# A change to a kernel

A Trainium2 kernel in raw Bass. Each change is traced through the code before it is run; then its result is given, and at the end why.

## The inputs

The reference program's inputs, by name, type and shape:

~~~text
L0_attn_x: float32 [8, 512, 512]
L0_attn_w_attn: float32 [512, 1536]
L0_attn_b_attn: float32 [1536]
L0_attn_w_proj: float32 [512, 512]
L0_attn_b_proj: float32 [512]
L0_ffn_w_fc: float32 [2048, 512]
L0_ffn_w_proj: float32 [512, 2048]
~~~

## The kernel

This version passes the check below. Parts that the changes do not touch are left out, as marked.

~~~python
import numpy as np
from contextlib import ExitStack
import concourse.bass as bass
from concourse import mybir
BATCHES, T, E, HEADS = 8, 512, 512, 16
HD = E // HEADS
F = 4 * E
PARTS = 128
TB = T // PARTS
EC = E // PARTS
FC = F // PARTS
VW = 2 * HD + 1
# ... lines 13 to 16 left out
P_LIFT = 12 * float(np.log(2.0))
BIAS_UP = 16.0
ATTN_SCALE = float(E) ** -0.5
PROJ_K = ATTN_SCALE / S_UP
P_UP = 1.0 / (PROJ_K * BIAS_UP)
# ... lines 22 to 44 left out
def general_plan(prev, here, nxt, setup):
# ... lines 46 to 55 left out
    if here:
        for name, n in (("v", 0), ("oT", 0), ("oT", 1), ("proj", 0), ("oT", 2), ("proj", 1), ("oT", 3),
                        ("proj", 2), ("proj", 3), ("v", 1), ("x2T", 0), ("v", 2), ("x2T", 1), ("v", 3),
                        ("x2T", 2), ("x2T", 3)):
# ... lines 60 to 66 left out
AFTER_O = N_USUAL - 1 - general_plan(True, True, True, False)["oT", 3]
# ... lines 68 to 82 left out
    return N_USUAL * j + (N_FIRST + N_SETUP - N_USUAL)
def general_bank(j, k):
    at = general_base(j) if isinstance(j, int) else N_FIRST + N_SETUP
    return (at + k) % 3
assert N_USUAL % 3 == 0 and len(FIRST_MAX) + PAIRS_BEFORE == EARLY
def need(eng, semaphore, count):
    if not isinstance(count, int) or count > 0:
        eng.wait_ge(semaphore, count)
def build(nc, x, w_attn, b_attn, w_proj, b_proj, w_fc, w_down, rope, out):
    f32, f16, bf16 = mybir.dt.float32, mybir.dt.float16, mybir.dt.bfloat16
    ALU = mybir.AluOpType
    ACT = mybir.ActivationFunctionType
    AX = mybir.AxisListType
    HI, LO = 0, 1
    x_v = x.rearrange("(r p) e -> p r e", p=PARTS)
    out_v = out.rearrange("(r p) e -> r p e", p=PARTS)
    with ExitStack() as ctx:
        def sb(name, shape, dt):
            return ctx.enter_context(nc.sbuf_tensor(name, shape, dt))
        def sem(name):
            return ctx.enter_context(nc.semaphore(name))
        wa = sb("wa", [PARTS, 2, EC, 3 * E], f16)
        wp = sb("wp", [PARTS, 2, EC, E], f16)
        t1T = sb("t1T", [PARTS, EC, F], f16)
# ... lines 107 to 113 stand in the diff
        ones32 = sb("ones32", [PARTS, PARTS], f32)
        ident32 = sb("ident32", [PARTS, PARTS], f32)
        ident16 = sb("ident16", [PARTS, PARTS], f16)
        identb = sb("identb", [PARTS, PARTS], bf16)
        mask_b = sb("mask_b", [PARTS, PARTS], bf16)
        mask_rows = sb("mask_rows", [PARTS, T], f32)
        mhalf = sb("mhalf", [PARTS, TB], f32)
        qk = sb("qk", [PARTS, 2, HEADS, T], f16)
        v_sb = sb("v_sb", [PARTS, TB, HEADS, VW], f16)
        qkn = sb("qkn", [PARTS, 2, 4, T], f16)
        hT = sb("hT", [PARTS, 2, FC, T], f16)
        xT = sb("xT", [PARTS, 2, EC, T], f16)
        x2T = sb("x2T", [PARTS, 2, EC, T], f16)
        xo = sb("xo", [PARTS, TB, E], f32)
        xn = sb("xn", [PARTS, 2, E], f32)
        x1 = sb("x1", [PARTS, TB, E], f32)
        probs = sb("probs", [PARTS, 2, 2, 1280], f16)
        acc = sb("acc", [PARTS, T], f32)
        acc_add = sb("acc_add", [PARTS, T], f32)
# ... lines 133 to 136 left out
        m_half = sb("m_half", [HEADS * TB, 2, PARTS], f16)
# ... lines 138 to 148 left out
        gs = sb("gs", [PARTS, 2 * EC], f32)
# ... lines 150 to 155 left out
        PIECES = EC
        len_piece = FC * E // PIECES
        stage = hT[:, :, :, :].rearrange("p a c t -> p (a c t)").bitcast(f32)
        wa_in = stage[:, 0:EC * 3 * E].rearrange("p (c n) -> p c n", c=EC)
        y_sb = stage[:, 0:2 * E].rearrange("p (r e) -> p r e", r=2)
        xres = stage[:, 2 * E:6 * E].rearrange("p (b e) -> p b e", b=TB)
        oT = hT[:, 1, 8:12, :].rearrange("p c t -> p (c t)").rearrange(
            "p (r a c t) -> p r a c t", r=2, a=2, c=EC)
        temp = qk[:, :, :, :].rearrange("p a h t -> p (a h t)").bitcast(f32)
# ... lines 165 to 171 stand in the diff
        below = acc[:, :].bitcast(f16).rearrange("p (r e) -> p r e", r=2)
        unused_out = x2T[:, 0, :, :].rearrange("p c t -> p (c t)")
        score = [ctx.enter_context(nc.psum_tensor(f"score{i}", [PARTS, 512], f32)) for i in range(3)]
        gen = [ctx.enter_context(nc.psum_tensor(f"gen{i}", [PARTS, 512], f32)) for i in range(3)]
        pv = ctx.enter_context(nc.psum_tensor("pv", [PARTS, 512], f32))
        down = ctx.enter_context(nc.psum_tensor("down", [PARTS, 512], f32))
        SQ_STEPS = 3 * FC
        H_SUM, H_SQ = 264, 268
        x_in, xres_in = sem("x_in"), sem("xres_in")
        wv_in, wp_in, rope_in, rows_in = sem("wv_in"), sem("wp_in"), sem("rope_in"), sem("rows_in")
        wqk_in = [sem(f"wqk_in{c}") for c in range(EC)]
        wfc_in, wdown_in = ([sem(f"{n}{i}") for i in range(PIECES)] for n in ("wfc_in", "wdown_in"))
        stacked = [sem(f"stacked{g}") for g in range(4)]
        shift_rows = sem("shift_rows")
        stored = [sem(f"stored{i}") for i in range(2)]
        consts, rows_zero, ident_copy, k_rows = (
            sem(n) for n in ("consts", "rows_zero", "ident_copy", "k_rows"))
# ... lines 189 to 194 stand in the diff
        c_full, c_ready = sem("c_full"), sem("c_ready")
        g_full, g_drained = sem("g_full"), sem("g_drained")
        s_full, s_drained = sem("s_full"), sem("s_drained")
        pv_full, pv_drained = sem("pv_full"), sem("pv_drained")
        down_full, down_drained = sem("down_full"), sem("down_drained")
        hsum_full, hsq_full = sem("hsum_full"), sem("hsq_full")
        xn_ready, xT_hi, v_hi, qk_hi, h_full, exp_full = (
            sem(n) for n in ("xn_ready", "xT_hi", "v_hi", "qk_hi", "h_full", "exp_full"))
        gelu_done = sem("gelu_done")
        oT_hi, y_copied, xb_ready, xn2_ready, x2T_hi, fin_ready = (
            sem(n) for n in ("oT_hi", "y_copied", "xb_ready", "xn2_ready", "x2T_hi", "fin_ready"))
        m_neg, m_hi, o_sums, o_recip, o_ready, x1_ready = (
            sem(n) for n in ("m_neg", "m_hi", "o_sums", "o_recip", "o_ready", "x1_ready"))
        bn_done = [sem(f"bn_done{i}") for i in range(4)]
        mv_done = [sem(f"mv_done{i}") for i in range(4)]
        ln_terms = [sem(f"ln_terms{i}") for i in range(4)]
        h_step, h_terms = sem("h_step"), sem("h_terms")
        ln_pow = [sem(f"ln_pow{i}") for i in range(4)]
        ln_ready = [sem(f"ln_ready{i}") for i in range(4)]
        sq_step, out_ready = sem("sq_step"), sem("out_ready")
        signs = down[:, :].bitcast(f16)
# ... lines 216 to 222 left out
        last = [(BATCHES - 1, True, True, False, False), (BATCHES, True, False, False, False)]
# ... lines 224 to 232 left out
        def _(sp):
            sp.dma_start(xo[:, :, :], x_v[:, 0:TB, :]).then_inc(x_in, 16)
            wa_v = w_attn.rearrange("(c p) n -> p c n", p=PARTS)
            sp.dma_start(rope_sb.unsqueeze(1), rope.partition_broadcast(PARTS)).then_inc(rope_in, 16)
            sp.dma_start(wa_in[:, :, 2 * E:3 * E], wa_v[:, :, 2 * E:3 * E]).then_inc(wv_in, 16)
            for c in range(EC):
# ... lines 239 to 256 stand in the diff
                G, g0 = general_plan(prev, here, nxt, setup), general_base(j)
                S, s0 = score_plan(here, nxt), score_base(j)
                if nxt and here:
                    row = TB * (j + 1) if isinstance(j, int) else sp.snap(TB * (j + 1))
                    need(sp, xn_ready, TB * (j + 1))
                    if not setup:
                        sp.wait_ge(g_full, g0 - AFTER_O)
                    sp.dma_start(xo[:, :, :], x_v[:, bass.ds(row, TB), :]).then_inc(x_in, 16)
                def load_down(i):
                    sp.wait_ge(tern_ready, FC // PIECES * (i + 1))
                    sp.dma_start(stage[:, len_piece * i:len_piece * (i + 1)], w_down[PARTS * i:PARTS * (i + 1), :]
# ... lines 268 to 271 left out
                if here:
                    sp.wait_ge(g_drained, g0 + G["shift", 0] + 1)
                    for half in (HI, LO):
                        sp.dma_start(qk[96 + half:97 + half, 0, :, :].rearrange("o h (b t) -> o (h b) t", b=TB),
# ... lines 276 to 278 left out
                def store(tb):
                    row = TB * (j - 1) + tb if isinstance(j, int) else sp.snap(TB * (j - 1) + tb)
                    sp.wait_ge(out_ready, TB * (j - 1) + tb + 1)
                    sp.dma_start(out_v[bass.ds(row, 1), :, :].rearrange("r p e -> p (r e)"), xn[:, tb % 2, :]
                                 ).then_inc(stored[tb % 2], 16)
                def stack(g):
                    if here:
                        n = max(4 * g + 3, max(h for h, what in QK_AT.items() if what[0] == g) + 2)
                        sp.wait_ge(s_full, s0 + S["scores", n] + 3)
                    else:
                        sp.wait_ge(g_drained, g0 + G["qk", (g, 1)] + 1)
                    for i in range(4):
                        src = qkn[HD * i:HD * (i + 1), g % 2, :, :]
                        head = qk[:, :, 4 * g + i, :]
                        sp.dma_start(head[0:32, :, :], src[:, 1:3, :]).then_inc(stacked[g], 16)
                        sp.dma_start(head[32:64, :, :], src[:, 0:3:2, :]).then_inc(stacked[g], 16)
                        sp.dma_start(head[64:96, :, :], src[:, 1:4:2, :]).then_inc(stacked[g], 16)
                for g in range(4):
                    if g == 3 and here:
                        if prev:
                            sp.wait_ge(down_full, TB * j)
                        if setup:
                            sp.wait_ge(tern_ready, 2 * FC)
                        row = TB * j if isinstance(j, int) else sp.snap(TB * j)
                        sp.dma_start(xres, x_v[:, bass.ds(row, TB), :]).then_inc(xres_in, 16)
# ... lines 304 to 308 left out
            run(sp, iteration)
            for half in stored:
                sp.wait_ge(half, 16 * 2 * BATCHES)
        @block.tensor
        def _(pe):
# ... lines 314 to 324 stand in the diff
                    pe.wait_ge(sign_drained, PAIRS)
                nc.tensor.matmul(down[:, m:m + 1], ones32[:, :], gt[:, m:m + 1], start=True, stop=True
                                 ).then_inc(g_total, 1)
            def sign_turn(pair):
                if pair:
                    pe.wait_ge(sign_drained, pair)
                pe.wait_ge(tern_ready, 2 * pair + 2)
                for k in range(2):
                    for c in range(EC):
                        at = E * k + PARTS * c
                        mm = nc.tensor.transpose(signs[:, at:at + PARTS], t16[:, k, PARTS * c:PARTS * (c + 1)],
                                                 ident16[:, :])
                mm.then_inc(sign_full, 1)
            def iteration(j, prev, here, nxt, setup):
                G, g0 = general_plan(prev, here, nxt, setup), general_base(j)
                S, s0 = score_plan(here, nxt), score_base(j)
                def claim(name, n):
                    k = G[name, n]
                    need(pe, g_drained, g0 + k - 2)
                    return gen[general_bank(j, k)]
# ... lines 345 to 349 left out
                def turn(bank, block):
                    for c in range(EC):
                        mm = nc.tensor.transpose(bank[:, PARTS * c:PARTS * (c + 1)], block(c), ident32[:, :])
                    return mm
                def products(bank, pairs, start=True, stop=True):
                    for n, (a, b) in enumerate(pairs):
                        mm = nc.tensor.matmul(bank[:, :], a, b, start=(start and n == 0),
                                              stop=(stop and n == len(pairs) - 1))
                    return mm
                def up(u):
                    bank = claim("up", u)
                    cols = slice(PARTS * u, PARTS * (u + 1))
                    products(bank, [(t1T[:, c, cols], x2T[:, HI, c, :]) for c in range(EC)], stop=False)
                    if u == 0:
                        pe.wait_ge(g_drained, g0)
                    products(bank, [(t1T[:, c, cols], x2T[:, LO, c, :]) for c in range(EC)], start=False
                             ).then_inc(g_full, 1)
                def hidden_sums(u):
                    drained("up", u)
                    for half in (HI, LO):
                        for tb in range(TB):
                            first, final = u == 0 and half == HI, u == FC - 1 and half == LO
                            mm = nc.tensor.matmul(pv[:, H_SUM + tb:H_SUM + tb + 1],
                                                  hT[:, half, u, PARTS * tb:PARTS * (tb + 1)], ones16[:, 0:1],
                                                  start=first and tb == 0, stop=final, skip_group_check=True)
                    if u == FC - 1:
                        mm.then_inc(hsum_full, 1)
                def square_sums():
                    pe.wait_ge(sq_step, SQ_STEPS * j if here else SQ_STEPS * (j - 1) + FC - 1)
                    for tb in range(TB):
                        mm = nc.tensor.matmul(pv[:, H_SQ + tb:H_SQ + tb + 1], acc[:, PARTS * tb:PARTS * (tb + 1)],
                                              ones32[:, 0:1], start=True, stop=True)
                    mm.then_inc(hsq_full, 1)
                def ffn_down(tb, part):
# ... lines 384 to 387 left out
                    for u in range(4 * part, 4 * part + 4):
                        for half in (HI, LO):
                            mm = nc.tensor.matmul(down[:, :], hT[:, half, u, PARTS * tb:PARTS * (tb + 1)], t2T[:, u, :],
                                                  start=(u == 0 and half == HI), stop=(u == FC - 1 and half == LO))
                    if part == 3:
                        mm.then_inc(down_full, 1)
                def max_pass(u, ahead=0, in_general=False):
                    if u % 4 == 0:
                        pe.wait_ge(stacked[u // 4], 192 * (j + ahead + 1))
                    for i, tbs in enumerate(((3,), (0, 2), (1,))):
                        if in_general:
                            bank = claim("next max", 3 * u + i)
# ... lines 400 to 402 left out
                        for tb in tbs:
                            n = PARTS * (tb + 1)
                            mm = nc.tensor.matmul(bank[:, at:at + n], qk[0:96, 0, u, PARTS * tb:PARTS * (tb + 1)],
# ... lines 406 to 408 left out
                        mm.then_inc(g_full if in_general else s_full, 1)
                def scores(h):
# ... lines 411 to 417 left out
                    nc.tensor.matmul(bank[:, :].rearrange("p (b t) -> p b t", b=TB), identb[:, :],
                                     mask_b[:, :].unsqueeze(1).to_broadcast([PARTS, TB, PARTS]),
                                     start=True, stop=False, skip_group_check=True)
                    for s in range(TB):
                        mm = part(bank, PARTS * s, s, PARTS * s, PARTS * (s + 1), False)
                    mm.then_inc(s_full, 1)
                    bank = claim_score(("scores", h), 1)
                    part(bank, 0, 0, PARTS, T, True)
                    part(bank, 384, 2, 3 * PARTS, T, False).then_inc(s_full, 1)
                    bank = claim_score(("scores", h), 2)
                    part(bank, 0, 1, 2 * PARTS, T, True).then_inc(s_full, 1)
                def weigh(h):
# ... lines 430 to 433 left out
                    for tb in range(TB):
                        for s in range(tb + 1):
                            for half in (HI, LO):
                                at = block_at(s, tb)
                                mm = nc.tensor.matmul(pv[:, VW * tb:VW * (tb + 1)],
                                                      probs[:, h % 2, half, at:at + PARTS], v_sb[:, s, h, :],
                                                      start=(s == 0 and half == HI), stop=(s == tb and half == LO))
                    mm.then_inc(pv_full, 1)
                def x_turn(tb):
                    pe.wait_ge(xn_ready, TB * (j + 1) + tb + 1)
                    bank = claim("xT", tb)
                    turn(bank, lambda c: xn[:, tb % 2, PARTS * c:PARTS * (c + 1)]).then_inc(g_full, 1)
                def values(tb):
                    if not here and tb == 0:
                        drained("xT", 3)
                    bank = claim("v", tb)
# ... lines 450 to 456 stand in the diff
                        drained("xT", 3)
                    bank = claim("qk", (g, which))
                    cols = slice(E * which + PARTS * g, E * which + PARTS * (g + 1))
                    products(bank, [(wa[:, a, c, cols], xT[:, b, c, :]) for c in range(EC)
                                    for a, b in ((HI, HI), (HI, LO), (LO, HI))]).then_inc(g_full, 1)
                def o_turn(tb):
                    if tb == 0:
                        pe.wait_ge(o_ready, HEADS * (j + 1))
                    bank = claim("oT", tb)
                    turn(bank, lambda c: xo[:, tb, PARTS * c:PARTS * (c + 1)]).then_inc(g_full, 1)
# ... lines 467 to 476 stand in the diff
                def x2_turn(tb):
                    pe.wait_ge(xn2_ready, TB * j + tb + 1)
                    bank = claim("x2T", tb)
                    turn(bank, lambda c: xn[:, tb % 2, PARTS * c:PARTS * (c + 1)]).then_inc(g_full, 1)
                for u in range(FC):
                    if here and u == SHIFT_AT:
                        pe.wait_ge(s_drained, s0 + S["max", HEADS - 1] + 3)
                        bank = claim("shift", 0)
# ... lines 485 to 504 left out
                if here:
                    scores(0)
                if prev:
                    ffn_down(0, 2)
                    ffn_down(0, 3)
# ... lines 510 to 519 stand in the diff
                        if not here and QK_AT[h] == (0, 0):
                            bias_columns()
                        if not here and h in FIRST_MAX:
# ... lines 523 to 528 stand in the diff
                            ffn_down(tb, part)
                    if here:
                        if h + 1 < HEADS:
                            scores(h + 1)
                        elif nxt:
                            values(0)
# ... lines 535 to 547 left out
                if here:
# ... lines 549 to 558 left out
                    if setup:
                        pe.wait_ge(sign_drained, 2 * PAIRS)
                        for u in range(FC):
                            mm = nc.tensor.matmul(down[:, :], ones16[:, :], t2T[:, u, :], start=(u == 0),
                                                  stop=(u == FC - 1))
                        mm.then_inc(c_full, 1)
# ... lines 565 to 576 left out
        def _(act):
# ... lines 578 to 581 left out
            def iteration(j, prev, here, nxt, setup):
# ... lines 583 to 590 left out
                def hidden(u):
                    bank = filled("up", u)
                    nc.scalar.activation(hT[:, HI, u, :], bank[:, :], ACT.Gelu, scale=gam[:, 0:1])
# ... lines 594 to 604 left out
                def x_turned(tb):
                    high(xT[:, HI, :, PARTS * tb:PARTS * (tb + 1)], blocks(filled("xT", tb))).then_inc(xT_hi, 1)
                def values(tb):
                    bank = filled("v", tb)
                    if here and tb == 0:
                        act.wait_ge(pv_full, HEADS * (j + 1))
                    high(v_sb[:, tb, :, 0:HD], blocks(bank, HD)).then_inc(v_hi, 1)
# ... lines 612 to 618 stand in the diff
                         ).then_inc(qk_hi, 1)
                def exponents(h):
                    for i, n in enumerate(SCORE_W):
                        act.wait_ge(s_full, s0 + S["scores", h] + i + 1)
                        nc.scalar.activation(probs[:, h % 2, HI, 512 * i:512 * i + n], score[i][:, 0:n], ACT.Exp,
# ... lines 624 to 630 left out
                def o_turned(tb):
                    high(oT[:, tb % 2, HI, :, :], blocks(filled("oT", tb))).then_inc(oT_hi, 1)
                def copy_y(tb):
                    bank = filled("proj", tb)
# ... lines 635 to 642 left out
                def normalise2(tb):
# ... lines 644 to 646 left out
                    nc.scalar.activation(xn[:, tb % 2, :], x1[:, tb, :], ACT.Identity, bias=shift[:, L1, tb:tb + 1],
                                         scale=rstd[:, L1, tb:tb + 1]).then_inc(xn2_ready, 1)
                def x2_turned(tb):
                    high(x2T[:, HI, :, PARTS * tb:PARTS * (tb + 1)], blocks(filled("x2T", tb))).then_inc(x2T_hi, 1)
# ... lines 651 to 658 left out
                def sign_turned(pair):
                    act.wait_ge(sign_full, pair + 1)
                    if pair < PAIRS:
                        at = 2 * PARTS * pair
                        dst = t1T[:, :, at:at + 2 * PARTS].rearrange("p c (k t) -> p k c t", k=2)
                        src = signs.rearrange("p (k c t) -> p k c t", k=2, c=EC)
# ... lines 665 to 671 left out
                for u in range(FC):
# ... lines 673 to 682 left out
                    if nxt and u in X_AT:
                        if X_AT[u] == 0:
                            if not here:
                                act.wait_ge(wv_in, 16)
                                high(wa[:, HI, :, 2 * E:3 * E], wa_in[:, :, 2 * E:3 * E], scale=W_UP
# ... lines 688 to 693 left out
                if nxt and not here:
                    for c in range(EC):
                        act.wait_ge(rot_done, c + 1)
                        high(wa[:, HI, c, 0:2 * E], rot1[:, c % 2, :], scale=W_UP).then_inc(wqk_hi, 1)
                        values(c)
                for h in range(HEADS):
                    if nxt and h in QK_AT:
                        queries_keys(*QK_AT[h])
                    if nxt and not here:
                        if h == 3:
                            act.wait_ge(wp_in, 16)
                            high(wp[:, HI, :, :], x1[:, :, :], scale=W_UP).then_inc(wp_hi, 1)
# ... lines 706 to 753 left out
        def _(dve):
            V = nc.vector
            def low(out, whole, hi):
                return V.tensor_tensor(out, whole, hi, ALU.subtract)
            dve.wait_ge(consts, CONSTS)
            V.tensor_copy(ident16[:, :], ident32[:, :]).then_inc(ident_copy, 1)
            V.tensor_copy(identb[:, :], ident32[:, :]).then_inc(ident_copy, 1)
            V.tensor_copy(mask_b[:, :], m_stage).then_inc(ident_copy, 1)
            def rotation(c):
# ... lines 763 to 769 stand in the diff
            def rotated_low(c):
                dve.wait_ge(wqk_hi, c + 1)
                V.scalar_tensor_tensor(out=wa[:, LO, c, 0:2 * E], in0=rot1[:, c % 2, :], scalar=W_UP,
                                       in1=wa[:, HI, c, 0:2 * E], op0=ALU.mult, op1=ALU.subtract).then_inc(w_low, 1)
            def value_weights():
                dve.wait_ge(wv_hi, 1)
                for c in range(EC):
                    last_op = V.scalar_tensor_tensor(out=wa[:, LO, c, 2 * E:3 * E], in0=wa_in[:, c, 2 * E:3 * E],
                                                     scalar=W_UP, in1=wa[:, HI, c, 2 * E:3 * E],
# ... lines 779 to 795 stand in the diff
                dve.wait_ge(bias_cols, 1)
                V.tensor_scalar(qk_bias[:, :], down[:, 0:2 * EC], W_UP, None, ALU.mult).then_inc(w_ready, 1)
            def projection_weights():
                dve.wait_ge(wp_hi, 1)
                for c in range(EC):
# ... lines 801 to 806 stand in the diff
                def bank_of(name, n):
                    return gen[general_bank(j, G[name, n])]
                def blocks(bank, n=PARTS):
                    return bank[:, :].rearrange("p (c t) -> p c t", t=n)
                def magnitude(m):
                    dve.wait_ge(g_sums, PIECES * (m + 1))
                    V.tensor_reduce(gt[:, m:m + 1], gs[:, PIECES * m:PIECES * (m + 1)], AX.X, ALU.add
                                    ).then_inc(g_step, 1)
                def thresholds(m):
                    s0 = 1 + 5 * m
                    dve.wait_ge(g_total, m + 1)
                    V.tensor_scalar(gam[:, m:m + 1], down[:, m:m + 1], 1.0 / (F * E), None, ALU.mult
                                    ).then_inc(g_step, 1)
                    dve.wait_ge(g_step, s0 + 1)
                    V.tensor_scalar(theta[:, m, 0:1], gam[:, m:m + 1], EPS_BIT, 0.5, ALU.add, ALU.mult
                                    ).then_inc(g_step, 1)
                    V.tensor_scalar(theta[:, m, 1:2], gam[:, m:m + 1], EPS_BIT, -0.5, ALU.add, ALU.mult
                                    ).then_inc(g_step, 1)
                    V.tensor_tensor(g_sq[:, m:m + 1], gam[:, m:m + 1], gam[:, m:m + 1], ALU.mult).then_inc(g_step, 1)
                    dve.wait_ge(g_step, s0 + 4)
                    if m == 1:
                        V.reciprocal(g_sq[:, 0:1], g_sq[:, 1:2]).then_inc(g_step, 1)
                        dve.wait_ge(g_step, s0 + 5)
                        V.tensor_scalar(c_fin[:, :], g_sq[:, 0:1], EPS_LN, None, ALU.mult).then_inc(g_step, 1)
                        dve.wait_ge(g_step, s0 + 6)
                def ternary(pair):
                    for k in range(2):
# ... lines 834 to 844 left out
                        V.scalar_tensor_tensor(out=t16[:, k, :], in0=stage[:, E * u:E * (u + 1)],
                                               scalar=theta[:, m, 0:1], in1=below[:, k, :], op0=ALU.is_gt,
                                               op1=ALU.subtract).then_inc(tern_ready, 1)
                def hidden_low(u):
                    dve.wait_ge(h_full, FC * (j - 1) + u + 1)
                    low(hT[:, LO, u, :], bank_of("up", u)[:, :], hT[:, HI, u, :]).then_inc(g_drained, 1)
                def maxima(u, ahead=0, in_general=False):
# ... lines 852 to 856 left out
                    for i, tbs in enumerate(((3,), (0, 2), (1,))):
                        bank = bank_of("next max", 3 * u + i) if in_general else score[i]
                        at = 0
                        for tb in tbs:
                            n = PARTS * (tb + 1)
                            part = bank[:, at:at + n]
                            op = V.tensor_tensor_reduce(part, part, mask_rows[:, T - n:T], 1.0, -3.0e38, ALU.add,
# ... lines 864 to 866 left out
                def halve_maxima():
                    bank = bank_of("shift", 0)
                    dve.wait_ge(g_full, g0 + G["shift", 0] + 1)
                    V.tensor_scalar(m_f[:, :], bank[0:HEADS * TB, 0:PARTS], -1.0 / ROW_UP, P_LIFT * S_UP / ROW_UP,
                                    ALU.mult, ALU.add).then_inc(m_neg, 1)
                    dve.wait_ge(m_neg, j + 1)
                    V.tensor_copy(m_half[:, HI, :], m_f[:, :]).then_inc(m_hi, 1)
                    dve.wait_ge(m_hi, j + 1)
                    low(m_half[:, LO, :], m_f[:, :], m_half[:, HI, :]).then_inc(g_drained, 1)
                def moments(ln, tb):
                    V.tensor_scalar(negm[:, ln, tb:tb + 1], bn[:, ln, tb, 1:2], bn[:, ln, tb, 4:5], -0.5,
                                    ALU.add, ALU.mult)
# ... lines 879 to 881 left out
                def x_moments(tb):
# ... lines 883 to 887 left out
                    if tb == TB - 1:
                        dve.wait_ge(mv_done[LX], TB * (j + 2))
                        terms(LX, slice(0, TB), EPS_LN, None, ALU.add)
                def hidden_mean():
# ... lines 892 to 894 left out
                    V.tensor_scalar(h_negm[:, :], pv[:, H_SUM:H_SUM + TB], -1.0 / F, None, ALU.mult
                                    ).then_inc(h_step, 1)
                    dve.wait_ge(h_step, 3 * (j - 1) + 1)
                def hidden_variance():
# ... lines 899 to 901 left out
                    V.tensor_tensor(h_msq[:, :], h_negm[:, :], h_negm[:, :], ALU.mult).then_inc(h_step, 1)
                    dve.wait_ge(h_step, 3 * (j - 1) + 2)
                    V.scalar_tensor_tensor(out=h_var[:, :], in0=pv[:, H_SQ:H_SQ + TB], scalar=1.0 / F,
                                           in1=h_msq[:, :], op0=ALU.mult, op1=ALU.subtract).then_inc(h_step, 1)
                    dve.wait_ge(h_step, 3 * (j - 1) + 3)
                    V.tensor_scalar(e_fin[:, :], h_var[:, :], EPS_BIT, c_fin[:, 0:1], ALU.add, ALU.mult
                                    ).then_inc(h_terms, 1)
                def final(tb):
# ... lines 910 to 912 left out
                    V.scalar_tensor_tensor(out=xn[:, tb % 2, :], in0=c_sum[:, :], scalar=h_negm[:, tb:tb + 1],
                                           in1=down[:, :], op0=ALU.mult, op1=ALU.add).then_inc(down_drained, 1)
# ... lines 915 to 920 left out
                def final_terms(tb):
# ... lines 922 to 925 left out
                    V.tensor_tensor(veps[:, LF, tb:tb + 1], mv[:, LF, tb, 1:2], e_fin[:, tb:tb + 1], ALU.add
                                    ).then_inc(ln_terms[LF], 1)
                def x_low(tb):
                    dve.wait_ge(xT_hi, TB * (j + 1) + tb + 1)
                    cols = slice(PARTS * tb, PARTS * (tb + 1))
                    low(xT[:, LO, :, cols], blocks(bank_of("xT", tb)), xT[:, HI, :, cols]).then_inc(g_drained, 1)
                def v_low(tb):
                    dve.wait_ge(v_hi, TB * (j + 1) + tb + 1)
                    low(v_sb[:, tb, :, HD + 1:VW], blocks(bank_of("v", tb), HD), v_sb[:, tb, :, 0:HD]
                        ).then_inc(g_drained, 1)
                def qk_low(g, which):
                    dve.wait_ge(qk_hi, 8 * (j + 1) + 2 * g + which + 1)
                    V.scalar_tensor_tensor(out=qkn[:, g % 2, 3 * which, :], in0=bank_of("qk", (g, which))[:, :],
                                           scalar=qk_bias[:, EC * which + g:EC * which + g + 1],
                                           in1=qkn[:, g % 2, 1 + which, :], op0=ALU.add, op1=ALU.subtract
                                           ).then_inc(g_drained, 1)
                def probs_low(h):
                    for i, n in enumerate(SCORE_W):
                        dve.wait_ge(exp_full, 48 * j + 3 * h + i + 1)
                        at = 512 * i
                        low(probs[:, h % 2, LO, at:at + n], score[i][:, 0:n], probs[:, h % 2, HI, at:at + n]
                            ).then_inc(s_drained, 1)
                def head_output(h):
# ... lines 949 to 953 left out
                    V.tensor_reduce(oA[:, h % 2, :, :], pairs, AX.X, ALU.add).then_inc(pv_drained, 1)
# ... lines 955 to 958 left out
                    V.tensor_tensor(xo[:, :, HD * h:HD * (h + 1)], oA[:, h % 2, :, :],
                                    r_sum[:, h % 2, :].unsqueeze(2).to_broadcast([PARTS, TB, HD]), ALU.mult
                                    ).then_inc(o_ready, 1)
                def o_low(tb):
                    dve.wait_ge(oT_hi, TB * j + tb + 1)
                    low(oT[:, tb % 2, LO, :, :], blocks(bank_of("oT", tb)), oT[:, tb % 2, HI, :, :]
                        ).then_inc(g_drained, 1)
                def y_moments(tb):
                    n = TB * j + tb
                    dve.wait_ge(y_copied, n + 1)
                    V.bn_stats(bn[:, LP, tb, :], bank_of("proj", tb)[:, :]).then_inc(g_drained, 1)
                    dve.wait_ge(g_drained, g0 + G["proj", tb] + 1)
                    moments(LP, tb)
                    dve.wait_ge(mv_done[LP], n + 1)
                    terms(LP, slice(tb, tb + 1), EPS_LN / PROJ_K ** 2, None, ALU.add)
                def first_sum(tb):
                    n = TB * j + tb
                    dve.wait_ge(xb_ready, n + 1)
                    V.scalar_tensor_tensor(out=x1[:, tb, :], in0=y_sb[:, tb % 2, :], scalar=rstd[:, LP, tb:tb + 1],
                                           in1=xres[:, tb, :], op0=ALU.mult, op1=ALU.add).then_inc(x1_ready, 1)
                    dve.wait_ge(x1_ready, n + 1)
                    V.bn_stats(bn[:, L1, tb, :], x1[:, tb, :]).then_inc(bn_done[L1], 1)
# ... lines 981 to 983 left out
                    terms(L1, slice(tb, tb + 1), 1.0 + EPS_BIT, EPS_LN * EPS_BIT, ALU.mult, ALU.add)
                def x2_low(tb):
                    dve.wait_ge(x2T_hi, TB * j + tb + 1)
                    cols = slice(PARTS * tb, PARTS * (tb + 1))
                    low(x2T[:, LO, :, cols], blocks(bank_of("x2T", tb)), x2T[:, HI, :, cols]).then_inc(g_drained, 1)
# ... lines 989 to 1015 left out
                if nxt and not here:
                    value_weights()
                    for c in range(EC):
                        dve.wait_ge(rot_step, c + 1)
                        dve.wait_ge(rot_cross, 2 * c + 2)
                        V.tensor_tensor(rot1[:, c % 2, :], rot1[:, c % 2, :], rot2[:, c % 2, :], ALU.add
                                        ).then_inc(rot_done, 1)
                        if c >= 1:
                            rotated_low(c - 1)
                            if c + 1 < EC:
                                rotation(c + 1)
                            v_low(c - 1)
                    rotated_low(EC - 1)
# ... lines 1029 to 1031 left out
                for h in range(HEADS):
                    if setup and h == 2:
                        magnitude(1)
                    if nxt and h in QK_AT:
                        if not here and QK_AT[h] == (3, 1):
                            magnitude(0)
                        qk_low(*QK_AT[h])
                    if nxt and not here and h in FIRST_MAX:
# ... lines 1040 to 1045 stand in the diff
                        hidden_variance()
                        final_terms(0)
                    if here:
                        if nxt and h in STEP_MAX:
                            maxima(STEP_MAX[h], 1, in_general=True)
# ... lines 1051 to 1101 left out
                if setup:
                    dve.wait_ge(c_full, 1)
                    V.tensor_copy(c_sum[:, :], down[:, :]).then_inc(c_ready, 1)
            run(dve, iteration)
        @block.gpsimd
        def _(pool):
            P = nc.gpsimd
# ... lines 1109 to 1112 left out
            const(P.memset(ident32[:, :], 0.0))
            const(P.memset(mask_rows[:, :], 0.0))
            const(P.memset(m_stage, 0.0))
            const(P.memset(ones16[:, :], 1.0))
            const(P.memset(ones32[:, :], 1.0))
            const(P.memset(lift[:, :], BIAS_UP))
            const(P.memset(mhalf[:, :], -0.5))
# ... lines 1120 to 1126 stand in the diff
            const(P.affine_select(out=mask_rows[:, 3 * PARTS:T], in_=mask_rows[:, 3 * PARTS:T], compare_op=ALU.is_ge,
                                  fill=NEG, base=0, pattern=[[-1, PARTS]], channel_multiplier=1))
            const(P.affine_select(out=m_stage, in_=m_stage, compare_op=ALU.is_ge, fill=NEG, base=0,
                                  pattern=[[1, PARTS]], channel_multiplier=-1))
            assert n_const[0] == CONSTS
            def crossed(out, w, n):
# ... lines 1133 to 1135 left out
                for k in range(2):
                    sin = s2[:, :, k].unsqueeze(1).to_broadcast([n, 2, E // 2])
                    P.tensor_tensor(o2[:, :, :, k], w2[:, :, :, 1 - k], sin, ALU.mult).then_inc(rot_cross, 1)
            def crossed_weights():
                pool.wait_ge(rope_in, 16)
                for c in range(EC):
                    pool.wait_ge(wqk_in[c], 16)
                    if c >= 2:
                        pool.wait_ge(rot_done, c - 1)
                    crossed(rot2[:, c % 2, :], wa_in[:, c, 0:2 * E], PARTS)
                pool.wait_ge(rows_in, 80)
                crossed(b_r2, b_row, 1)
            def iteration(j, prev, here, nxt, setup):
                G, g0 = general_plan(prev, here, nxt, setup), general_base(j)
                S, s0 = score_plan(here, nxt), score_base(j)
                def power(ln, tbs, terms_n, n):
                    pool.wait_ge(ln_terms[ln], terms_n)
                    width = tbs.stop - tbs.start
                    P.tensor_tensor(rstd[:, ln, tbs], veps[:, ln, tbs], mhalf[:, 0:width], ALU.pow
                                    ).then_inc(ln_pow[ln], 1)
                    pool.wait_ge(ln_pow[ln], n)
                    P.tensor_tensor(shift[:, ln, tbs], negm[:, ln, tbs], rstd[:, ln, tbs], ALU.mult
# ... lines 1158 to 1161 left out
                def squares(u):
                    if not here:
                        if u:
# ... lines 1165 to 1167 left out
                            P.tensor_tensor(acc[:, :], acc[:, :], xn[:, u % 2, :], ALU.add).then_inc(sq_step, 1)
# ... lines 1169 to 1174 left out
                    P.tensor_tensor(whole[:, :], hT[:, HI, u, :], hT[:, LO, u, :], ALU.add).then_inc(sq_step, 1)
                    pool.wait_ge(sq_step, n + 1)
                    P.tensor_tensor(whole[:, :], whole[:, :], whole[:, :], ALU.mult).then_inc(sq_step, 1 if u else 2)
                    if u:
                        pool.wait_ge(sq_step, n + 2)
                        P.tensor_tensor(acc[:, :], acc[:, :], acc_add[:, :], ALU.add).then_inc(sq_step, 1)
                def under(n):
# ... lines 1182 to 1186 left out
                    P.tensor_scalar(below[:, n % 2, :], stage[:, E * u:E * (u + 1)], theta[:, m, 1:2], None,
                                    ALU.is_lt).then_inc(tern_half, 1)
                def finish(tb):
                    n = TB * (j - 1) + tb
                    pool.wait_ge(fin_ready, n + 1)
                    P.tensor_tensor(xn[:, tb % 2, :], xn[:, tb % 2, :], x1[:, tb, :], ALU.add).then_inc(out_ready, 1)
# ... lines 1193 to 1220 left out
def rope_table():
    freqs = (np.float32(THETA) ** (-(np.arange(0, HD, 2, dtype=np.float32) / np.float32(HD)))).astype(np.float32)
    angle = np.outer(np.arange(HEADS, dtype=np.float32), freqs).astype(np.float32)
    cos = np.repeat(np.cos(angle), 2, axis=1).reshape(1, E)
    sin = np.stack([-np.sin(angle), np.sin(angle)], axis=-1).reshape(1, E)
    return np.concatenate([cos, sin], axis=1).astype(np.float32)
def kernel(L0_attn_x, L0_attn_w_attn, L0_attn_b_attn, L0_attn_w_proj, L0_attn_b_proj, L0_ffn_w_fc, L0_ffn_w_proj):
    import concourse.bacc as bacc
    from concourse.bass_utils import run_bass_kernel_spmd
    arrays = {
        "x": np.ascontiguousarray(L0_attn_x).reshape(BATCHES * T, E),
        "w_attn": np.ascontiguousarray(L0_attn_w_attn),
        "b_attn": np.ascontiguousarray(L0_attn_b_attn).reshape(1, 3 * E),
        "w_proj": np.ascontiguousarray(L0_attn_w_proj),
        "b_proj": np.ascontiguousarray(L0_attn_b_proj).reshape(1, E),
        "w_fc": np.ascontiguousarray(L0_ffn_w_fc),
        "w_down": np.ascontiguousarray(L0_ffn_w_proj),
        "rope": rope_table(),
    }
    nc = bacc.Bacc("TRN2", target_bir_lowering=False, num_devices=1)
    args = [nc.dram_tensor(n, a.shape, mybir.dt.float32, kind="ExternalInput").ap() for n, a in arrays.items()]
    out = nc.dram_tensor("out", (BATCHES * T, E), mybir.dt.float32, kind="ExternalOutput").ap()
    build(nc, *args, out)
    result = run_bass_kernel_spmd(nc, [arrays], core_ids=[0])
    return result.results[0]["out"].reshape(BATCHES, T, E)
~~~

## The check

Each version is built for the chip and then run in the instruction-level simulator with its race detector on. The run must end, and the outputs must be finite and agree with the reference within bounds. A version can fail by a data race, a semaphore race, a deadlock, NaN or inf, wrong values, a read of memory that it has not written, or a refusal by the build. The simulator fills memory that was never written with NaN and refuses most reads of bytes that still belong to an earlier tile.

## Change 1, to the kernel above

~~~diff
--- before.py
+++ after.py
@@ -107,7 +107,6 @@
         t2T = sb("t2T", [PARTS, FC, E], f16)
         c_sum = sb("c_sum", [PARTS, E], f32)
         qk_bias = sb("qk_bias", [PARTS, 2 * EC], f32)
-        v_bias = sb("v_bias", [PARTS, E], f16)
         p_bias = sb("p_bias", [PARTS, E], f16)
         lift = sb("lift", [PARTS, PARTS], f16)
         ones16 = sb("ones16", [PARTS, PARTS], f16)
@@ -165,7 +164,9 @@
         rot1 = temp[:, 0:2048].rearrange("p (r n) -> p r n", r=2)
         rot2 = temp[:, 2048:4096].rearrange("p (r n) -> p r n", r=2)
         b_row, b_r1, b_r2 = (temp[0:1, 4096 + 1024 * i:5120 + 1024 * i] for i in range(3))
-        vb_in, pb_in = temp[:, 7168:7680], temp[:, 7680:8192]
+        row_stage = x2T[:, 1, :, :].rearrange("p c t -> p (c t)").bitcast(f32)
+        vb_cols = row_stage[:, 0:33 * EC].rearrange("p (c r) -> p c r", r=33)
+        pb_in = row_stage[:, 512:1024]
         rope_sb = probs[:, 0, :, :].rearrange("p a n -> p (a n)").bitcast(f32)[:, 0:2 * E]
         m_stage = acc[:, 0:PARTS]
         t16 = acc_add[:, :].bitcast(f16).rearrange("p (r e) -> p r e", r=2)
@@ -189,6 +190,7 @@
         wv_hi, wp_hi, rot_cross, rot_step, rot_done, wqk_hi = (
             sem(n) for n in ("wv_hi", "wp_hi", "rot_cross", "rot_step", "rot_done", "wqk_hi"))
         w_low, w_ready, bias_step, bias_cols = (sem(n) for n in ("w_low", "w_ready", "bias_step", "bias_cols"))
+        v_proj, p_step = sem("v_proj"), sem("p_step")
         dve_half = sem("dve_half")
         g_sums, g_step, g_total, tern_half, tern_ready, sign_full, sign_drained = (
             sem(n) for n in ("g_sums", "g_step", "g_total", "tern_half", "tern_ready", "sign_full", "sign_drained"))
@@ -239,18 +241,19 @@
                 sp.dma_start(wa_in[:, c, 0:2 * E], wa_v[:, c, 0:2 * E]).then_inc(wqk_in[c], 16)
             sp.wait_ge(rows_zero, 1)
             for p in (0, 32):
-                sp.dma_start(vb_in[p:p + 1, :], b_attn[:, 2 * E:3 * E]).then_inc(rows_in, 16)
+                sp.dma_start(vb_cols[:, :, p], b_attn[:, 2 * E:3 * E].rearrange("o (c p) -> p (o c)", p=PARTS)
+                             ).then_inc(rows_in, 16)
                 sp.dma_start(pb_in[p:p + 1, :], b_proj[:, :]).then_inc(rows_in, 16)
             sp.dma_start(b_row, b_attn[:, 0:2 * E]).then_inc(rows_in, 16)
             sp.dma_start(x1[:, :, :], w_proj.rearrange("(c p) n -> p c n", p=PARTS)).then_inc(wp_in, 16)
             for i in PIECE_ORDER:
                 if i < PIECES - 1:
-                    sp.wait_ge(w_low, 2 + i + 2)
+                    sp.wait_ge(w_low, 1 + i + 2)
                 per = FC // PIECES
                 sp.dma_start(stage[:, len_piece * i:len_piece * (i + 1)].rearrange("p (u d) -> p u d", u=per),
                              w_fc.rearrange("(u p) d -> p u d", p=PARTS)[:, per * i:per * (i + 1), :]
                              ).then_inc(wfc_in[i], 16)
-            sp.wait_ge(w_ready, 2)
+            sp.wait_ge(w_ready, 1)
             sp.dma_start(qk[96:98, 1, :, :], t16[96:98, 0, :].unsqueeze(1).to_broadcast([2, HEADS, T])
                          ).then_inc(k_rows, 16)
             def iteration(j, prev, here, nxt, setup):
@@ -314,11 +317,19 @@
             pe.wait_ge(consts, CONSTS)
             pe.wait_ge(ident_copy, 3)
             def bias_columns():
-                pe.wait_ge(bias_step, 4)
+                pe.wait_ge(bias_step, 2)
                 for i in range(2 * EC):
                     mm = nc.tensor.matmul(down[:, i:i + 1], b_r1[:, PARTS * i:PARTS * (i + 1)], ones32[0:1, 0:1],
                                           start=True, stop=True)
                 mm.then_inc(bias_cols, 1)
+            def value_bias_projected():
+                pe.wait_ge(wp_in, 16)
+                pe.wait_ge(rows_in, 80)
+                pe.wait_ge(w_ready, 1)
+                for c in range(EC):
+                    mm = nc.tensor.matmul(down[0:33, :], vb_cols[:, c, :], x1[:, c, :], start=(c == 0),
+                                          stop=(c == EC - 1))
+                mm.then_inc(v_proj, 1)
             def gamma_total(m):
                 pe.wait_ge(g_step, 5 * m + 1)
                 if m:
@@ -450,7 +461,7 @@
                     rows = slice(PARTS * tb, PARTS * (tb + 1))
                     cols = slice(2 * E, 3 * E)
                     products(bank, [(xT[:, a, c, rows], wa[:, b, c, cols]) for c in range(EC)
-                                    for a, b in ((HI, HI), (HI, LO), (LO, HI))] + [(lift[:, :], v_bias[:, :])]
+                                    for a, b in ((HI, HI), (HI, LO), (LO, HI))]
                              ).then_inc(g_full, 1)
                 def queries_keys(g, which):
                     if (g, which) == (0, 0) and here:
@@ -467,10 +478,11 @@
                 def project(tb):
                     if setup and tb == 0:
                         pe.wait_ge(w_ready, 3)
+                    bank = claim("proj", tb)
+                    products(bank, [(lift[:, :], p_bias[:, :])], stop=False)
                     pe.wait_ge(oT_hi, TB * j + tb + 1)
-                    bank = claim("proj", tb)
-                    products(bank, [(lift[:, :], p_bias[:, :])] + [(oT[:, tb % 2, HI, c, :], wp[:, b, c, :])
-                                                                  for c in range(EC) for b in (HI, LO)], stop=False)
+                    products(bank, [(oT[:, tb % 2, HI, c, :], wp[:, b, c, :]) for c in range(EC) for b in (HI, LO)],
+                             start=False, stop=False)
                     drained("oT", tb)
                     products(bank, [(oT[:, tb % 2, LO, c, :], wp[:, HI, c, :]) for c in range(EC)], start=False
                              ).then_inc(g_full, 1)
@@ -510,10 +522,10 @@
                     if not here:
                         square_sums()
                 if nxt and not here:
-                    pe.wait_ge(w_low, 2)
+                    pe.wait_ge(w_low, 1)
                     for tb in range(TB):
                         values(tb)
-                    pe.wait_ge(w_low, 2 + EC)
+                    pe.wait_ge(w_low, 1 + EC)
                 for h in range(HEADS):
                     if nxt and h in QK_AT:
                         queries_keys(*QK_AT[h])
@@ -523,6 +535,8 @@
                             max_pass(FIRST_MAX[h], 1)
                         if not here and QK_AT[h] == (3, 1):
                             gamma_total(0)
+                    if nxt and not here and h == 5:
+                        value_bias_projected()
                     pieces = DOWN_AT.get(h, ()) if prev else ()
                     if h:
                         for tb, part in pieces:
@@ -612,7 +626,7 @@
                 def queries_keys(g, which):
                     bank = filled("qk", (g, which))
                     if not here and (g, which) == (0, 0):
-                        act.wait_ge(w_ready, 2)
+                        act.wait_ge(w_ready, 1)
                     if which == 0:
                         need(act, stacked[(g - 2) % 4], 192 * (j + 1 + (1 if g >= 2 else 0)))
                     high(qkn[:, g % 2, 1 + which, :], bank[:, :], bias=qk_bias[:, EC * which + g:EC * which + g + 1]
@@ -763,7 +777,7 @@
                 cos2 = rope_sb[:, 0:E].unsqueeze(1).to_broadcast([PARTS, 2, E])
                 dve.wait_ge(wqk_in[c], 16)
                 if c >= 2:
-                    dve.wait_ge(w_low, 2 + c - 1)
+                    dve.wait_ge(w_low, 1 + c - 1)
                 V.tensor_tensor(rot1[:, c % 2, :].rearrange("p (a e) -> p a e", a=2),
                                 wa_in[:, c, 0:2 * E].rearrange("p (a e) -> p a e", a=2), cos2, ALU.mult
                                 ).then_inc(rot_step, 1)
@@ -779,17 +793,11 @@
                                                      op0=ALU.mult, op1=ALU.subtract)
                 last_op.then_inc(w_low, 1)
                 dve.wait_ge(rows_in, 80)
-                V.tensor_copy(v_bias[:, :], vb_in).then_inc(bias_step, 1)
-                V.tensor_scalar(p_bias[:, :], pb_in, P_UP, None, ALU.mult).then_inc(bias_step, 1)
-                dve.wait_ge(bias_step, 2)
-                low(v_bias[32:33, :], vb_in[32:33, :], v_bias[32:33, :]).then_inc(w_low, 1)
                 c_row = rope_sb[0:1, 0:E].unsqueeze(1).to_broadcast([1, 2, E])
                 V.tensor_tensor(b_r1.rearrange("p (a e) -> p a e", a=2), b_row.rearrange("p (a e) -> p a e", a=2),
                                 c_row, ALU.mult).then_inc(bias_step, 1)
-                V.scalar_tensor_tensor(out=p_bias[32:33, :], in0=pb_in[32:33, :], scalar=P_UP,
-                                       in1=p_bias[32:33, :], op0=ALU.mult, op1=ALU.subtract).then_inc(w_ready, 1)
             def biases():
-                dve.wait_ge(bias_step, 3)
+                dve.wait_ge(bias_step, 1)
                 dve.wait_ge(rot_cross, 2 * EC + 2)
                 V.tensor_tensor(b_r1, b_r1, b_r2, ALU.add).then_inc(bias_step, 1)
             def bias_ready():
@@ -801,6 +809,15 @@
                     last_op = V.scalar_tensor_tensor(out=wp[:, LO, c, :], in0=x1[:, c, :], scalar=W_UP,
                                                      in1=wp[:, HI, c, :], op0=ALU.mult, op1=ALU.subtract)
                 last_op.then_inc(w_ready, 1)
+            def projection_bias():
+                dve.wait_ge(v_proj, 1)
+                V.scalar_tensor_tensor(out=pb_in[0:33, :], in0=down[0:33, :], scalar=ATTN_SCALE, in1=pb_in[0:33, :],
+                                       op0=ALU.mult, op1=ALU.add).then_inc(p_step, 1)
+                dve.wait_ge(p_step, 1)
+                V.tensor_scalar(p_bias[:, :], pb_in, P_UP, None, ALU.mult).then_inc(p_step, 1)
+                dve.wait_ge(p_step, 2)
+                V.scalar_tensor_tensor(out=p_bias[32:33, :], in0=pb_in[32:33, :], scalar=P_UP,
+                                       in1=p_bias[32:33, :], op0=ALU.mult, op1=ALU.subtract).then_inc(w_ready, 1)
             def iteration(j, prev, here, nxt, setup):
                 G, g0 = general_plan(prev, here, nxt, setup), general_base(j)
                 S, s0 = score_plan(here, nxt), score_base(j)
@@ -1040,6 +1057,8 @@
                         maxima(FIRST_MAX[h], 1)
                     if nxt and not here and h == 3:
                         projection_weights()
+                    if nxt and not here and h == 6:
+                        projection_bias()
                     if prev and h in FINAL_AT:
                         final(FINAL_AT[h])
                     if prev and here and h == SQUARES_AT:
@@ -1120,7 +1139,7 @@
             const(P.memset(mx[:, :], 0.0))
             const(P.memset(t16[:, 0, :], ROW_UP))
             const(P.memset(v_sb[:, :, :, HD:HD + 1], 1.0))
-            P.memset(temp[:, 7168:8192], 0.0).then_inc(rows_zero, 1)
+            P.memset(row_stage, 0.0).then_inc(rows_zero, 1)
             pool.wait_ge(consts, 3)
             const(P.affine_select(out=ident32[:, :], in_=ident32[:, :], compare_op=ALU.not_equal, fill=1.0, base=0,
                                   pattern=[[-1, PARTS]], channel_multiplier=1))
~~~

### Trace

1. Hunks in order.
- `v_bias` is removed.
- `vb_in`/`pb_in` leave `temp`. `row_stage` (x2T LO viewed as f32, 1024 words) now holds `vb_cols` (words 0..131) and `pb_in` (512..1023).
- Semaphores `v_proj` and `p_step` are new.
- The SP loads of the value bias become two strided column DMAs. SP waits on `w_low` and `w_ready` each drop by one.
- On PE, the `bias_step` wait goes 4 to 2, and the new `value_bias_projected` writes `down[0:33]` at h == 5.
- `values` loses its bias product.
- `project` claims its bank and issues the bias product before the `oT_hi` wait.
- PE and DVE counts on `w_low` and ACT's count on `w_ready` drop by one.
- DVE loses the old bias ops and gains `projection_bias` at h == 6.
- The Pool memset moves to `row_stage`.

2. Space and views. x2T[:, 1] has 4*512 f16 = 4096 bytes = 1024 f32. `vb_cols` takes 33*4 = 132 words, disjoint from `pb_in`. SBUF use shrinks by 1 KiB. `unused_out` is x2T[:, 0, ...], the other half.

3. Could the strided DMA be malformed? Its destination `vb_cols[:, :, p]` is [128, 4], step 33 words, partitions in dim 0. Its source, columns 1024..1535 rearranged to `p (o c)`, is [128, 4] with step 128. Merging `o` of size 1 has the same form as `"r p e -> p (r e)"` on one row in the store. A strided last dim costs one descriptor per element by the Trainium skill's DMA page: 512 per DMA, 32 data descriptors per engine over 16 engines, far below 65,535. That is slow but legal. Whether the builder wants an explicit permission for it is not shown.

4. Who writes each byte of `row_stage` before use? Pool memsets all 1024 words and increments `rows_zero`; SP waits for 1 before the DMAs. Five DMAs (two `vb_cols`, two `pb_in`, one `b_row`) give 80. PE waits `rows_in` 80 before reading `vb_cols`. DVE waits 80 in `value_weights`, before `projection_bias`. Columns 1..31 and rows 1..31, 33..127 stay zero, so nothing unwritten is read.

5. Is `row_stage` overwritten too early? `x2_low` writes x2T LO in iteration 0. It waits `x2T_hi`, which follows `project`, which in setup waits `w_ready` 3, the increment on the last `projection_bias` op. PE's reads of `vb_cols` precede `v_proj`, on which DVE waited. Ordered.

6. Count of `w_low`. Now `value_weights` gives 1 and `rotated_low(c)` gives 2+c. PE waits 1 for values and 1+4 = 5 for all chunks. `rotation(c)` waits c, which is `rotated_low(c-2)`: for c = 2, value 2 is `rotated_low(0)`. SP piece i waits i+3, which is `rotated_low(i+1)`. Piece 0 covers words 0..2047, chunks 0 and 1 of 1536 words; piece 2 covers 4096..6143, chunks 2 and 3, and waits 5. Each fits.

7. Count of `bias_step`: the b_r1 multiply gives 1, `biases` waits 1 and adds to give 2, and PE waits 2. Count of `w_ready`: `bias_ready` 1, `projection_weights` at h == 3 gives 2, `projection_bias` at h == 6 gives 3. ACT and SP wait 1, and `project` waits 3. All increments come from DVE, in order. The call of `bias_ready` is in left-out lines; ACT's first queries need it before h reaches 3.

8. Does the k_rows DMA at `w_ready` 1 lose protection? It writes qk[96:98, 1], which is temp words 4096..8191 on partitions 96 and 97. The old memset and bias reads there are gone; b_row, b_r1 and b_r2 are on partition 0, and rot1/rot2 are in words 0..4095. Its source t16 is a const, and `w_ready` 1 follows `bias_cols`, which follows PE's wait on `consts`. Protected.

9. Bank `down`. `bias_columns` writes down[:, 0:8] and DVE reads it with the `w_ready` 1 increment. `value_bias_projected` waits for that before writing. DVE reads after `v_proj` 1, then waits `p_step` 1. Does `gamma_total(0)` then collide? It waits `g_step` 1, from `magnitude(0)` at the h of (3,1). Eight entries have distinct h, so the last, if taken in order, is at h 7 or more, after `projection_bias` in DVE's program. The table itself is left out, but the printed `stack` and the head order make (3,1) last likely. `sign_turn` needs `tern_ready`, hence thresholds, hence later still.

10. Operands. lhsT `vb_cols[:, c, :]` is [128, 33] f32, rhs `x1[:, c, :]` is [128, 512] f32, and the output is 33 partitions of one 2 KiB bank; the group starts at c 0 and stops at c 3. PE waits `wp_in` 16 for x1. The DVE op takes one PSUM input and one SBUF input, both from partition 0, and writes SBUF in place element by element. The partition-32 op has all operands starting at 32. Next x1 write: `first_sum`, on DVE after `v_proj`.

11. Same-engine DVE order: the pb_in write is waited for by `p_step` 1 and p_bias by `p_step` 2, so no stale read arises.

12. Deadlock? New edges: PE h 5 waits `wp_in`, `rows_in` and `w_ready` 1, all produced without PE beyond `bias_columns`. DVE h 6 waits for PE h 5. PE work up to h 5 pairs with DVE work at the same or an earlier h (`qk_low`), issued before DVE's h 6 wait. ACT h 3 copies wp after `wp_in`. No cycle.

13. `project`: `claim` waits g0+k-2, so the drain of slot k-3 in the same bank is done before the bias product. p_bias never changes after setup. The oT reads still follow `oT_hi` and `drained("oT", tb)`. Start is on the lift product only, and the two later calls use start=False, so one group accumulates.

14. Values. The old sum was ATTN_SCALE*((o + bv) Wp) + bp, because o is divided by its row sum, so the weights add up to 1. From `PROJ_K = ATTN_SCALE / S_UP` and `P_UP`, p_bias stands for a bias added after ATTN_SCALE. The new bias is bp + ATTN_SCALE*(bv Wp), with bv split by `(c p)` just as x1's rows are. Row 0 gives the high half; row 32 holds the same f32 sum and becomes the remainder. The unscaled x1 is used with unscaled bv. Algebra agrees.

15. Weighing: the riskiest new access is the full-bank write of `down` at h 5, closed by `pe.wait_ge(w_ready, 1)` before it and by `dve.wait_ge(p_step, 1)` ahead of `magnitude(0)` after it. Residual doubt lies with the strided DMA at the build and with left-out call sites. The forecast is a pass.

Verdict before the run: it passes the check (chance of passing: 83 in 100).

### Result

The version was refused by the build.

~~~text
ValueError: Your last dimension for x2T ap.ap=[[2048, 128], [33, 4]] isn't contiguous! This results in O(n) DMAs for 1 element each. Fix or silence with `dma_start(..., allow_slow_non_contiguous=True)` or `with nc.allow_non_contiguous_dma(reason=...)`, which add [1, 1] padding
  line 1262, in kernel: build(nc, *args, out)
  line 234, in build: @block.sync
  line 244, in _: sp.dma_start(vb_cols[:, :, p], b_attn[:, 2 * E:3 * E].rearrange("o (c p) -> p (o c)", p=PARTS)
~~~

## Trying a fix

The build refuses the first `vb_cols[:, :, p]` load. `vb_cols` keeps 33 f32 words per chunk, so fixing `p` leaves [[2048, 128], [33, 4]]: 2048 words is the x2T row, 33 the step between four single elements. The source, `rearrange("o (c p) -> p (o c)", p=PARTS)`, steps 128 as well, so a reordered destination alone would not cure it. Trace step 3 counted these descriptors but left the builder's rule open. The change set this off by loading the value bias as columns. A repair can load contiguous rows and make the columns on chip. Rows 0 and 32 fit in `row_stage` words 0..511; a product with `ident32[:, 0:33]` turns each chunk of 128 into 33 columns of `down`, and DVE copies them back.

~~~diff
--- before.py
+++ after.py
@@ -167,5 +167,5 @@
         row_stage = x2T[:, 1, :, :].rearrange("p c t -> p (c t)").bitcast(f32)
         vb_cols = row_stage[:, 0:33 * EC].rearrange("p (c r) -> p c r", r=33)
-        pb_in = row_stage[:, 512:1024]
+        vb_in, pb_in = row_stage[:, 0:512], row_stage[:, 512:1024]
         rope_sb = probs[:, 0, :, :].rearrange("p a n -> p (a n)").bitcast(f32)[:, 0:2 * E]
         m_stage = acc[:, 0:PARTS]
@@ -242,6 +242,5 @@
             sp.wait_ge(rows_zero, 1)
             for p in (0, 32):
-                sp.dma_start(vb_cols[:, :, p], b_attn[:, 2 * E:3 * E].rearrange("o (c p) -> p (o c)", p=PARTS)
-                             ).then_inc(rows_in, 16)
+                sp.dma_start(vb_in[p:p + 1, :], b_attn[:, 2 * E:3 * E]).then_inc(rows_in, 16)
                 sp.dma_start(pb_in[p:p + 1, :], b_proj[:, :]).then_inc(rows_in, 16)
             sp.dma_start(b_row, b_attn[:, 0:2 * E]).then_inc(rows_in, 16)
@@ -318,5 +317,10 @@
             pe.wait_ge(ident_copy, 3)
             def bias_columns():
+                pe.wait_ge(rows_in, 80)
                 pe.wait_ge(bias_step, 2)
+                for c in range(EC):
+                    at = 2 * EC + 33 * c
+                    nc.tensor.matmul(down[:, at:at + 33], vb_in[:, PARTS * c:PARTS * (c + 1)], ident32[:, 0:33],
+                                     start=True, stop=True)
                 for i in range(2 * EC):
                     mm = nc.tensor.matmul(down[:, i:i + 1], b_r1[:, PARTS * i:PARTS * (i + 1)], ones32[0:1, 0:1],
@@ -803,4 +807,5 @@
             def bias_ready():
                 dve.wait_ge(bias_cols, 1)
+                V.tensor_copy(vb_cols, down[:, 2 * EC:2 * EC + 33 * EC].rearrange("p (c r) -> p c r", r=33))
                 V.tensor_scalar(qk_bias[:, :], down[:, 0:2 * EC], W_UP, None, ALU.mult).then_inc(w_ready, 1)
             def projection_weights():
~~~

Both value-bias loads are now contiguous rows and `rows_in` still ends at 80. The columns use words 8..139 of `down`. The copy overwrites `vb_in` only after `bias_cols`, when PE has read it, and PE reads the copy only after `w_ready` 1, whose increment follows on DVE. No space is added. The risk is that the build stopped before the rest of the change was tried, including the f32 product into 33 partitions and the left-out call sites. Chance of passing: 84 in 100.

The patched version passed the check.

The run confirms that contiguous row loads get past the builder and that the columns made on chip pass the check; the patched version was not run on a chip. The patch cures the fault for the check and keeps the whole change, at the cost of four small products and one DVE copy in setup. Its added `pe.wait_ge(rows_in, 80)` was not tested alone: DVE already waits for that count before it increments `bias_step`.

## Why change 1 failed

The rule comes from the message: in raw Bass, a `dma_start` whose access pattern does not end in a contiguous dimension is refused at the build unless the call or its context permits it, and this line does neither. The Trainium skill's DMA page gives the one-descriptor-per-element cost and advises a contiguous last dim. Before the change, `vb_in[p:p + 1, :]` loaded the value bias as whole rows, so its innermost step was 1 on both sides.

On a chip. The build refuses this version, so no program exists and nothing reaches a chip.

The trace in hindsight. Step 3 reached the line and stopped short. It computed "[128, 4], step 33 words" and counted 512 descriptors, then concluded "slow but legal" and noted that an explicit permission "is not shown". Legality for the builder was assumed from the descriptor limit of 65,535, which says nothing of the last step.

Its comparison with the store holds for the merging of a size-1 dim, but it says nothing of the last step: that store's `"r p e -> p (r e)"` keeps e innermost at step 1, while `"o (c p) -> p (o c)"` leaves c innermost. The neighbouring `pb_in[p:p + 1, :]` loads are contiguous, so they gave no evidence that the builder takes a strided last dim, and the new line carried no permission.

Step 15 named the full-bank write of `down` as the riskiest access and listed the strided DMA only as residual doubt. The counts in steps 6 and 7 hold on recount, and the patched version keeps them. It also keeps the order that step 9 gives for `down`, with the copy to `vb_cols` read out of that bank before the increment to `w_ready` 1.

To carry over. When a change in raw Bass gives a `dma_start` a new access pattern, such as a column of a rearranged view, work out the step of the last dim on both sides; if it is more than 1 and neither the call nor its context permits a non-contiguous DMA, expect the build to refuse it, whatever the descriptor count.
